# A change to a kernel

A Trainium2 kernel in raw Bass. Each change is traced through the code before it is run; then its result is given, and at the end why.

## The inputs

From the reference program:

~~~python
kernel_name = 'mk_seq_preln_d4_jaxref_r8_6b16f7'
~~~

The reference program's inputs, by name, type and shape:

~~~text
L0_attn_x: float32 [8, 512, 128]
L0_attn_Wq: float32 [128, 128]
L0_attn_Wk: float32 [128, 64]
L0_attn_Wv: float32 [128, 64]
L0_attn_memory: float32 [64, 64]
L0_attn_memory_norm: float32 [64]
L0_attn_memory_weight: float32 [1]
L0_ffn_gate_v: float32 [8, 128]
L0_ffn_gate_g: float32 [8]
L0_ffn_gate_b: float32 [8]
L0_ffn_w1_v: float32 [8, 512, 128]
L0_ffn_w1_g: float32 [8, 512]
L0_ffn_b1: float32 [8, 512]
L0_ffn_w2_v: float32 [8, 128, 512]
L0_ffn_w2_g: float32 [8, 128]
L0_ffn_b2: float32 [8, 128]
L1_attn_qK: float32 [128, 128]
L1_attn_qV: float32 [128, 128]
L1_attn_kK: float32 [128, 128]
L1_attn_kV: float32 [128, 128]
L1_attn_vK: float32 [128, 128]
L1_attn_vV: float32 [128, 128]
L1_attn_pK: float32 [128, 128]
L1_attn_pV: float32 [128, 128]
L1_attn_fK: float32 [512, 128]
L1_attn_fV: float32 [512, 128]
L1_ffn_Wg: float32 [128, 6]
L1_ffn_bg: float32 [6]
L1_ffn_W1: float32 [6, 128, 256]
L1_ffn_b1: float32 [6, 256]
L1_ffn_W2: float32 [6, 256, 128]
L1_ffn_b2: float32 [6, 128]
L2_attn_fw_in_w: float32 [512, 128]
L2_attn_fw_conv_w: float32 [256, 1, 4]
L2_attn_fw_conv_b: float32 [256]
L2_attn_fw_xproj_w: float32 [40, 256]
L2_attn_fw_dt_w: float32 [256, 8]
L2_attn_fw_dt_b: float32 [256]
L2_attn_fw_Alog: float32 [256, 16]
L2_attn_fw_Dp: float32 [256]
L2_attn_fw_out_w: float32 [128, 256]
L2_attn_bw_in_w: float32 [512, 128]
L2_attn_bw_conv_w: float32 [256, 1, 4]
L2_attn_bw_conv_b: float32 [256]
L2_attn_bw_xproj_w: float32 [40, 256]
L2_attn_bw_dt_w: float32 [256, 8]
L2_attn_bw_dt_b: float32 [256]
L2_attn_bw_Alog: float32 [256, 16]
L2_attn_bw_Dp: float32 [256]
L2_attn_bw_out_w: float32 [128, 256]
L2_attn_proj_w: float32 [128, 256]
L2_attn_proj_b: float32 [128]
L2_attn_ln_w: float32 [128]
L2_attn_ln_b: float32 [128]
L2_ffn_gate_W: float32 [128, 8]
L2_ffn_W1: float32 [8, 128, 64]
L2_ffn_b1: float32 [8, 64]
L2_ffn_W2: float32 [8, 64, 128]
L2_ffn_b2: float32 [8, 128]
L2_ffn_Ws1: float32 [128, 64]
L2_ffn_bs1: float32 [64]
L2_ffn_Ws2: float32 [64, 128]
L2_ffn_bs2: float32 [128]
L2_ffn_route_scale: float32 []
L3_attn_Wq: float32 [128, 128]
L3_attn_Wk: float32 [128, 128]
L3_attn_Wv: float32 [128, 128]
L3_ffn_gate_w: float32 [16, 128]
L3_ffn_expert_bias: float32 [16]
L3_ffn_w_gate: float32 [16, 128, 128]
L3_ffn_w_up: float32 [16, 128, 128]
L3_ffn_w_down: float32 [16, 128, 128]
L3_ffn_shared_gate_w: float32 [128, 128]
L3_ffn_shared_up_w: float32 [128, 128]
L3_ffn_shared_down_w: float32 [128, 128]
~~~

## The kernel

This version passes the check below. Parts that the changes do not touch are left out, as marked.

~~~python
from contextlib import ExitStack
import concourse.bass as bass
from concourse import mybir
F32 = mybir.dt.float32
BF16 = mybir.dt.bfloat16
ALU = mybir.AluOpType
ACT = mybir.ActivationFunctionType
AX = mybir.AxisListType
P = 128
NB = 8
L = 512
T = NB * L
NT = T // P
TC = L // P
# ... lines 15 to 23 left out
    def __init__(self, eng, sem, base=0):
        self.eng, self.sem, self.value = eng, sem, base
# ... lines 26 to 73 left out
def layer_norm(nc, S, src, dst, finish=None):
    call = S.ln_calls
# ... lines 76 to 80 left out
    base = NB * call
    with ExitStack() as ctx:
        sq = [ctx.enter_context(nc.sbuf_tensor(f"ln_sq{call}_{k}", [P, L], F32)) for k in range(2)]
        parts = ctx.enter_context(nc.sbuf_tensor(f"ln_parts{call}", [P, 96], F32))
        part = ctx.enter_context(nc.sbuf_tensor(f"ln_part{call}", [P, NT], BF16))
        rest = ctx.enter_context(nc.sbuf_tensor(f"ln_rest{call}", [P, NT], F32))
        rows = ctx.enter_context(nc.sbuf_tensor(f"ln_rows{call}", [96, P], BF16))
        std = ctx.enter_context(nc.sbuf_tensor(f"ln_std{call}", [P, NT], F32))
        v = ctx.enter_context(nc.sbuf_tensor(f"ln_v{call}", [P, NT], F32))
        rstd = ctx.enter_context(nc.sbuf_tensor(f"ln_rstd{call}", [P, NT], F32))
        mean = ctx.enter_context(nc.psum_tensor(f"ln_mean{call}", [P, 4, L], F32))
        spread = mean
        var = ctx.enter_context(nc.psum_tensor(f"ln_var{call}", [P, NT], F32))
        turned = ctx.enter_context(nc.psum_tensor(f"ln_turned{call}", [96, P], F32))
# ... lines 95 to 105 left out
        def _(pe):
# ... lines 107 to 127 left out
            pe.wait_ge(S.ln_rstd, call + 1)
            nc.tensor.transpose(turned[:, :], parts[:, :], S.ident[:, :]).then_inc(S.ln_turned, 1)
            pe.wait_ge(S.setup_step, 6)
            pe.wait_ge(S.ln_rows, call + 1)
# ... lines 132 to 138 left out
        def _(dve):
# ... lines 140 to 145 left out
            dve.wait_ge(S.ln_std, call + 1)
            chain = Chain(dve, S.ln_step, 8 * call)
# ... lines 148 to 160 left out
            dve.wait_ge(S.ln_turned, call + 1)
            nc.vector.tensor_copy(rows[:, :], turned[:, :]).then_inc(S.ln_rows, 1)
            with dve.Fori(0, NB) as c:
# ... lines 164 to 166 left out
                if finish is not None:
# ... lines 168 to 180 left out
        def _(pool):
            for buf in clears:
                nc.gpsimd.memset(buf[:, :], 0.0).then_inc(S.cleared, 1)
            if call == 0:
                build_selectors(nc, S, pool)
def gates(nc, S, f, h):
    E, EG, K, kind = f.E, f.EG, f.K, f.kind
    with ExitStack() as ctx:
# ... lines 189 to 207 left out
        def wide(col):
            return col[:, :].rearrange("p (t o) -> p t o", o=1).to_broadcast([P, NT, E])
# ... lines 210 to 212 left out
        def _(pe):
# ... lines 214 to 220 left out
            for c in range(NB):
                if c >= 2:
                    pe.wait_ge(f.turned_copied, c - 1)
                    if f.b2 is not None:
# ... lines 225 to 245 left out
        def _(dve):
# ... lines 247 to 253 left out
            elif kind == "sigmoid":
# ... lines 255 to 268 left out
            else:
                step(nc.vector.tensor_scalar(picked[:, :, :], rank[:, :, :], float(K), None, ALU.is_lt))
                if kind == "softmax":
                    step(nc.vector.tensor_reduce(top[:, :], key[:, :, :], AX.X, ALU.max))
                    nc.vector.tensor_tensor(score[:, :, :], key[:, :, :], wide(top),
# ... lines 274 to 280 left out
                step(nc.vector.tensor_tensor(gate[:, :, 0:E], picked[:, :, :], wide(total), ALU.mult))
# ... lines 282 to 291 left out
            if f.b2 is not None:
# ... lines 293 to 297 left out
def experts(nc, S, f, h):
    U, R, LAG = len(f.units), 4, 2
    gated = f.units[0].up is not None
# ... lines 301 to 308 left out
    with ExitStack() as ctx:
# ... lines 310 to 323 left out
        def _(pe):
            with pe.Fori(0, NB) as c:
                for step in range(U + LAG):
# ... lines 327 to 336 left out
                    if step >= LAG:
# ... lines 338 to 341 left out
                        nc.tensor.matmul(y[:, :], unit.w2, s[:, u % R, :], start=(u == 0),
                                         stop=(u == U - 1 and f.b2 is None)).then_inc(f.used, 1)
# ... lines 344 to 348 left out
                if f.b2 is not None:
# ... lines 350 to 352 left out
        def _(act):
            with act.Fori(0, NB) as c:
                for u, unit in enumerate(f.units):
# ... lines 356 to 358 left out
                    nc.scalar.activation(a[:, u % R, :], hid[:, slot, :], f.func,
                                         bias=unit.bias if unit.bias is not None else 0.0,
                                         scale=unit.scale if unit.scale is not None else 1.0).then_inc(f.activated, 1)
        @block.vector
        def _(dve):
# ... lines 364 to 374 left out
            with dve.Fori(0, NB) as c:
# ... lines 376 to 386 left out
                if f.b2 is not None:
                    dve.wait_ge(f.summed, c + 1)
                else:
                    dve.wait_ge(f.used, U * c + 2 * U)
                nc.vector.tensor_tensor(S.x[:, chunk(c)], S.x[:, chunk(c)], y[:, :], ALU.add).then_inc(f.added, 1)
def normalise_weights(nc, S, f):
    E, HT = f.E, 4
    with ExitStack() as ctx:
        sq = [ctx.enter_context(nc.sbuf_tensor(f"wn_sq{k}", [P, L], F32)) for k in range(2)]
        norm1 = ctx.enter_context(nc.sbuf_tensor("wn_norm1", [P, E * HT], F32))
        norm2 = ctx.enter_context(nc.sbuf_tensor("wn_norm2", [P, E * D], F32))
        normr = ctx.enter_context(nc.sbuf_tensor("wn_normr", [P, E], F32))
        ss1 = ctx.enter_context(nc.psum_tensor("wn_ss1", [P, L], F32))
        ss2 = ctx.enter_context(nc.psum_tensor("wn_ss2", [P, E * D], F32))
        ssr = ctx.enter_context(nc.psum_tensor("wn_ssr", [P, L], F32))
        block = ctx.enter_context(nc.Block())
        jobs = [f.w1[:, j * L:(j + 1) * L] for j in range(E)] + [f.w2[:, j * L:(j + 1) * L] for j in range(E)]
        @block.scalar
        def _(act):
            act.wait_ge(f.loaded, 16 * f.n_loads)
            for n, w in enumerate(jobs + [f.router]):
                if n >= 2:
                    act.wait_ge(f.wn_summed, n - 1)
                nc.scalar.activation(sq[n % 2][:, 0:w.shape[1]], w, ACT.Square).then_inc(f.wn_squared, 1)
            act.wait_ge(f.wn_summed, 2 * E + 1)
            nc.scalar.activation(norm1[:, :], ss1[:, 0:E * HT], ACT.Sqrt).then_inc(f.wn_rooted, 1)
            nc.scalar.activation(norm2[:, :], ss2[:, :], ACT.Sqrt).then_inc(f.wn_rooted, 1)
            nc.scalar.activation(normr[:, :], ssr[:, 0:E], ACT.Sqrt).then_inc(f.wn_rooted, 1)
        @block.tensor
        def _(pe):
            for n in range(2 * E + 1):
                pe.wait_ge(f.wn_squared, n + 1)
                if n < E:
                    for t in range(HT):
                        last = nc.tensor.matmul(ss1[:, n * HT + t:n * HT + t + 1], sq[n % 2][:, t * P:(t + 1) * P],
                                                S.ones[:, 0:1], start=True, stop=True)
                elif n < 2 * E:
                    e = n - E
                    for t in range(HT):
                        last = nc.tensor.matmul(ss2[:, e * D:(e + 1) * D], S.ones[:, :],
                                                sq[n % 2][:, t * D:(t + 1) * D], start=(t == 0), stop=(t == HT - 1))
                else:
                    last = nc.tensor.matmul(ssr[:, 0:E], S.ones[:, :], sq[n % 2][:, 0:E], start=True, stop=True)
                last.then_inc(f.wn_summed, 1)
        @block.vector
        def _(dve):
            step = Chain(dve, f.step)
            dve.wait_ge(f.wn_rooted, 3)
            for norm, gain in ((norm1, f.g1), (norm2, f.g2), (normr, f.router_gain)):
                step(nc.vector.tensor_scalar(norm[:, :], norm[:, :], 1e-12, None, ALU.max))
                step(nc.vector.reciprocal(norm[:, :], norm[:, :]))
                step(nc.vector.tensor_tensor(norm[:, :], norm[:, :], gain, ALU.mult))
            assert step.value == f.prep_steps - 1
            step(nc.vector.tensor_copy(f.scale1[:, :], norm1[:, :]))
            nc.vector.tensor_tensor(f.router, f.router, normr[:, :], ALU.mult).then_inc(f.prep_done, 1)
            w2 = f.w2[:, :].rearrange("p (e t d) -> p e t d", e=E, t=HT)
            nc.vector.tensor_tensor(w2, w2, norm2[:, :].rearrange("p (e o d) -> p e o d", e=E, o=1)
                                    .to_broadcast([P, E, HT, D]), ALU.mult).then_inc(f.prep_done, 1)
H, DH = 16, 8
ROWS = 9 * DH
MAX_AT = 96
MASKED = -1e30
BEHIND = 4
class Attention:
    pass
def new_attention(nc, S, name, KVH, causal):
    a = Attention()
    a.name, a.KVH, a.causal = name, KVH, causal
    a.scale = float(DH) ** -0.5
    a.q_rows = nc.dram_tensor(f"{name}_q_rows", (H, ROWS, T), BF16).ap()
    a.k_rows = nc.dram_tensor(f"{name}_k_rows", (KVH, ROWS, T), BF16).ap()
    a.v = nc.dram_tensor(f"{name}_v_rows", (T, KVH * DH), F32).ap()
    a.max_rows = nc.dram_tensor(f"{name}_max_rows", (2, 4, 12, L), BF16).ap()
    a.pv = nc.dram_tensor(f"{name}_pv_rows", (NB, 4, P, L), F32).ap()
    return a
def attention_semaphores(S):
    s, sem = State(), S.sem
    s.calls = 0
    s.stack = [[sem(f"at_stack{k}{g}") for g in range(4)] for k in range(2)]
    s.v_loaded = [sem("at_v0"), sem("at_v1")]
# ... lines 467 to 472 stand in the diff
    s.max_turned = sem("at_max_turned")
    s.max_parts = sem("at_max_parts")
    s.max_copied = sem("at_max_copied")
    s.max_step = sem("at_max_step")
    s.max_stored = sem("at_max_stored")
    s.max_loaded = [sem("at_max_l0"), sem("at_max_l1")]
    s.st_done = sem("at_st_done")
    s.exp_done = sem("at_exp_done")
    s.pv_done = sem("at_pv_done")
    s.evacuated = sem("at_evacuated")
    s.pv_stored = [sem("at_pv_s0"), sem("at_pv_s1")]
    s.step = sem("at_step")
    S.at = s
    S.setup_primes += [(s.maxed, 2), (s.exp_done, 2), (s.pv_done, 2), (s.evacuated, 2)]
def attend(nc, S, a):
    s, KVH, HK = S.at, a.KVH, H // a.KVH
    call = s.calls
    s.calls += 1
    with ExitStack() as ctx:
        def sb(name, shape, dt=F32):
            return ctx.enter_context(nc.sbuf_tensor(f"{a.name}_{name}", shape, dt))
        def ps(name, shape):
            return ctx.enter_context(nc.psum_tensor(f"{a.name}_{name}", shape, F32))
        q = [sb(f"q{k}", [P, H, L], BF16) for k in range(2)]
        kk = [sb(f"k{k}", [P, KVH, L], BF16) for k in range(2)]
        v_in = [sb(f"v_in{k}", [P, TC, KVH * DH]) for k in range(2)]
        v = [sb(f"v{k}", [P, TC, KVH, 32]) for k in range(2)]
        prob = [sb(f"prob{k}", [P, 4, 2 * L]) for k in range(2)]
        top = sb("top", [P, TC, H])
        max_rest = sb("max_rest", [P, TC, 4])
        max_part = sb("max_part", [P, TC, 4, 4], BF16)
        max_row = [sb(f"max_row{k}", [16, L], BF16) for k in range(2)]
        pv_sb = [sb(f"pv_sb{k}", [P, L]) for k in range(2)]
        if a.causal:
            mask_q = sb("mask_q", [P, P], BF16)
            mask_k = sb("mask_k", [P, P], BF16)
        st = ps("st", [P, 2, 2 * L])
        sc = ps("sc", [P, 2, L])
        pv = ps("pv", [P, 2, L])
        block = ctx.enter_context(nc.Block())
        if a.causal:
# ... lines 514 to 519 stand in the diff
            body(0, True, False, 0)
            body(1, True, True, 1)
            with eng.Fori(1, NB // 2) as i:
                for k in range(2):
                    body(2 * i + k, True, True, k)
            body(NB, False, True, 0)
        def waves(b, A, B):
            for w in range(8):
                if w < BEHIND:
                    yield w, (b - 1 if B else None), w + 8 - BEHIND, 1
                else:
                    yield w, (b if A else None), w - BEHIND, 0
        nB = call * NB
        @block.sync
# ... lines 534 to 540 stand in the diff
                alone(sp, S)
                sp.dma_start(q[k][0:ROWS, 4 * g:4 * g + 4, :],
                             a.q_rows[4 * g:4 * g + 4, :, chunk(b)].rearrange("h r n -> r h n")).then_inc(s.stack[k][g], 16)
                n = 4 // HK
                sp.dma_start(kk[k][0:ROWS, n * g:n * g + n, :],
                             a.k_rows[n * g:n * g + n, :, chunk(b)].rearrange("h r n -> r h n")).then_inc(s.stack[k][g], 16)
            def store(b, g):
                sp.wait_ge(s.evacuated, (nB + b) * 4 + g + 3)
                alone(sp, S)
                sp.dma_start(a.pv[bass.ds(b, 1), g].rearrange("o p n -> (o p) n"),
                             pv_sb[g % 2][:, :]).then_inc(s.pv_stored[g % 2], 16)
            def load_v(b, k, first=False):
                if not first:
                    sp.wait_ge(s.v_ready, nB + b - 1)
                alone(sp, S)
                sp.dma_start(v_in[k][:, :, :], a.v[chunk(b), :].rearrange("(t p) c -> p t c", p=P)
                             ).then_inc(s.v_loaded[k], 16)
            def body(b, A, B, k):
                first = isinstance(b, int) and b == 0
                last = isinstance(b, int) and b == NB - 1
                if A and not last:
                    for g in range(2):
                        load(b + 1, g, 1 - k, first=first)
                    load_v(b + 1, 1 - k, first=first)
                for g in range(1, 4):
                    if B:
                        store(b - 1, g)
                    if A and not last and g < 3:
                        load(b + 1, g + 1, 1 - k, first=first)
                if A:
                    store(b, 0)
# ... lines 572 to 577 stand in the diff
                for k in range(2):
                    body(2 * i + k, True, True, k)
            body(NB - 2, True, True, 0)
            body(NB - 1, True, True, 1)
            body(NB, False, True, 0)
            for k in range(2):
# ... lines 584 to 595 stand in the diff
            if a.causal:
                nc.gpsimd.memset(mask_q[:, :], 0.0).then_inc(s.step, 1)
                nc.gpsimd.memset(mask_k[:, :], 0.0).then_inc(s.step, 1)
                pool.wait_ge(s.step, 2 * call + 4)
                nc.gpsimd.affine_select(out=mask_q[:, :], in_=mask_q[:, :], compare_op=ALU.is_ge, fill=MASKED,
                                        base=0, pattern=[[-1, P]], channel_multiplier=1).then_inc(s.step, 1)
                nc.gpsimd.affine_select(out=mask_k[:, :], in_=mask_k[:, :], compare_op=ALU.is_ge, fill=MASKED,
                                        base=0, pattern=[[1, P]], channel_multiplier=-1).then_inc(s.step, 1)
            def split(b, g):
                most = top[:, :, 4 * g:4 * g + 4]
                pool.wait_ge(s.maxed, (nB + b) * 64 + 16 * g + 16 + 2)
                pool.wait_ge(s.max_turned, 4 * (nB + b) + g)
                alone(pool, S)
                chain = Chain(pool, s.max_step, 5 * (4 * (nB + b) + g) + call + 1)
                chain(nc.gpsimd.tensor_scalar(max_rest[:, :, :], most, -1.0, None, ALU.mult))
                alone(pool, S)
                chain(nc.gpsimd.tensor_copy(max_part[:, :, 0, :], max_rest[:, :, :]))
                alone(pool, S)
                chain(nc.gpsimd.tensor_tensor(max_rest[:, :, :], max_rest[:, :, :], max_part[:, :, 0, :], ALU.subtract))
                alone(pool, S)
                chain(nc.gpsimd.tensor_copy(max_part[:, :, 1, :], max_rest[:, :, :]))
                alone(pool, S)
                nc.gpsimd.tensor_tensor(max_part[:, :, 2, :], max_rest[:, :, :], max_part[:, :, 1, :], ALU.subtract
                                        ).then_inc(s.max_parts, 1)
                pool.sem_inc(s.max_step, 1)
            def body(b, A, B, k):
                if not A:
                    return
                pool.wait_ge(s.v_loaded[k], 16 * ((nB + b) // 2 + 1) if isinstance(b, int)
                             else 16 * (nB // 2) + 8 * (b - k) + 16)
                if not (isinstance(b, int) and b < 2):
                    pool.wait_ge(s.pv_done, (nB + b) * 8 - 6)
                alone(pool, S)
                nc.gpsimd.tensor_copy(v[k][:, :, :, 0:DH], v_in[k][:, :, :].rearrange("p t (h d) -> p t h d", d=DH)
                                      ).then_inc(s.v_ready, 1)
                for g in range(4):
                    split(b, g)
                    pool.wait_ge(s.max_copied, 4 * (nB + b) + g + 1)
                    alone(pool, S)
                    nc.gpsimd.dma_start(a.max_rows[k, g], max_row[g % 2][0:12, :]).then_inc(s.max_stored, 16)
                    pool.wait_ge(s.max_stored, 64 * (nB + b) + 16 * g + 16)
                    alone(pool, S)
                    nc.gpsimd.dma_start(q[k][MAX_AT:MAX_AT + 3, 4 * g:4 * g + 4, :].rearrange("r h n -> r (h n)"),
                                        a.max_rows[k, g].rearrange("(i h) n -> i (h n)", i=3)).then_inc(s.max_loaded[k], 16)
            steps(pool, body)
        @block.tensor
        def _(pe):
            if a.causal:
                pe.wait_ge(s.step, 2 * call + 6)
            def score_tile(b, n, t, k):
                pe.wait_ge(s.maxed, (nB + b) * 64 + 4 * n + t + 1)
                if t == 0 and n % 4 == 1 and not (isinstance(b, int) and b == 0 and call == 0 and n < 4):
                    pe.wait_ge(s.max_copied, 4 * (nB + b) + n // 4)
                if n % 4 == 0 and t == 0:
                    pe.wait_ge(s.stack[k][n // 4], 32 * ((nB + b) // 2 + 1) if isinstance(b, int)
                               else 16 * nB + 16 * (b - k) + 32)
                w = (t + 1) * P if a.causal else L
                last = nc.tensor.matmul(sc[:, t % 2, 0:w], q[k][0:MAX_AT, n, t * P:(t + 1) * P], kk[k][0:MAX_AT, n // HK, 0:w],
                                        start=True, stop=not a.causal)
                if a.causal:
                    last = nc.tensor.matmul(sc[:, t % 2, t * P:w], S.ident_b[:, :], mask_q[:, :], start=False, stop=True)
                last.then_inc(s.scored, 1)
            def scores_of_keys(bb, w, j, k):
                g, kp = w // 2, w % 2
                n = 4 * g + j
                if kp == 0 and j == 0:
                    pe.wait_ge(s.max_loaded[k], 64 * ((nB + bb) // 2) + 16 * g + 16 if isinstance(bb, int)
                               else 32 * nB + 32 * (bb - k) + 16 * g + 16)
                pe.wait_ge(s.exp_done, (nB + bb) * 32 + 4 * w + j + 1)
                for kt in range(2):
                    col, first, wide = SPAN[kp][kt]
                    key = (2 * kp + kt) * P
                    last = nc.tensor.matmul(st[:, j % 2, col:col + wide], kk[k][:, n // HK, key:key + P],
                                            q[k][:, n, first:first + wide], start=True, stop=not a.causal)
                    if a.causal:
# ... lines 671 to 692 stand in the diff
                pe.wait_ge(s.maxed, reduced)
                for t in range(TC):
                    last = nc.tensor.matmul(sc[0:16, 0, t * P:(t + 1) * P], max_part[:, t, :, :].rearrange("p i h -> p (i h)"),
                                            S.ident_b[:, :], start=True, stop=True)
                last.then_inc(s.max_turned, 1)
# ... lines 698 to 720 stand in the diff
                            if w > 0 and A:
                                turn(b, w // 2 - 1, (nB + b) * 64 + 8 * w + 2 + 1 + 2)
                            elif w == 0 and B:
                                turn(b - 1, 3, (nB + b) * 64 + (2 + 1 if A else 0) + 2)
            steps(pe, body)
        @block.scalar
        def _(act):
            def exps(bb, w):
                kp = w % 2
                act.wait_ge(s.pv_done, (nB + bb) * 8 + w + 1)
                for j in range(4):
                    act.wait_ge(s.st_done, (nB + bb) * 32 + 4 * w + j + 1)
                    nc.scalar.activation(prob[w % 2][:, j, 0:width(kp)], st[:, j % 2, 0:width(kp)], ACT.Exp,
                                         scale=a.scale).then_inc(s.exp_done, 1)
            def evacuate(bb, g):
                act.wait_ge(s.pv_done, (nB + bb) * 8 + 2 * g + 2 + 2)
                if not (isinstance(bb, int) and bb == 0 and call == 0 and g < 2):
                    act.wait_ge(s.pv_stored[g % 2], 32 * (nB + bb) + 16 * (g // 2))
                nc.scalar.activation(pv_sb[g % 2][:, :], pv[:, g % 2, :], ACT.Copy).then_inc(s.evacuated, 1)
            def body(b, A, B, k):
                for w, bb, wb, odd in waves(b, A, B):
                    if bb is not None:
                        exps(bb, wb)
                        if wb % 2 == 0 and wb > 0:
                            evacuate(bb, wb // 2 - 1)
                    if w == BEHIND and B:
                        evacuate(b - 1, 3)
            steps(act, body)
        @block.vector
        def _(dve):
            for k in range(2):
                for g in range(4):
                    n = KVH // 4
                    nc.vector.memset(kk[k][64:P, n * g:n * g + n, :], 1.0).then_inc(s.k_ready, 1)
            def copy_rows(b, g):
                dve.wait_ge(s.max_turned, 4 * (nB + b) + g + 1)
                if not (isinstance(b, int) and b == 0 and call == 0 and g < 2):
                    dve.wait_ge(s.max_stored, 16 * (4 * (nB + b) + g - 1))
                nc.vector.tensor_copy(max_row[g % 2][:, :], sc[0:16, 0, :]).then_inc(s.max_copied, 1)
            def body(b, A, B, k):
                if not A:
                    copy_rows(b - 1, 3)
                    return
                for n in range(H):
                    for t in range(TC):
                        w = (t + 1) * P if a.causal else L
                        dve.wait_ge(s.scored, (nB + b) * 64 + 4 * n + t + 1)
                        nc.vector.tensor_reduce(top[:, t, n:n + 1], sc[:, t % 2, 0:w], AX.X, ALU.max
                                                ).then_inc(s.maxed, 1)
                    if n % 4 == 0:
                        if n > 0:
                            copy_rows(b, n // 4 - 1)
                        elif B:
                            copy_rows(b - 1, 3)
            steps(dve, body)
def split3(chain, eng, src, rest, parts, between=lambda: None):
    chain(eng.tensor_copy(parts[:, 0, :], src))
    chain(eng.tensor_tensor(rest, src, parts[:, 0, :], ALU.subtract))
    between()
    chain(eng.tensor_copy(parts[:, 1, :], rest))
    return eng.tensor_tensor(parts[:, 2, :], rest, parts[:, 1, :], ALU.subtract)
def store_parts(sp, dst, c, parts, heads, of_q, sem):
    for i in range(3):
        for j in range(3):
            r = DH * (3 * i + j)
            sp.dma_start(dst[:, r:r + DH, chunk(c)], parts[:, i if of_q else j, :]).then_inc(sem, 16)
STORES = 16 * 19
def projection_semaphores(S):
    s, sem = State(), S.sem
    s.calls, s.q_steps = 0, 0
    s.h_copied = sem("pj_h")
    s.projected = sem("pj_projected")
    s.copied = sem("pj_copied")
    s.q_parts, s.k_parts = sem("pj_q_parts"), sem("pj_k_parts")
    s.q_step, s.k_step = sem("pj_q_step"), sem("pj_k_step")
    s.stored = [sem("pj_stored0"), sem("pj_stored1")]
    S.pj = s
    S.setup_primes += [(s.copied, 3), (s.q_parts, 2), (s.k_parts, 2), (s.stored[0], STORES), (s.stored[1], STORES)]
def layer0_project(nc, S, inp, a):
    s, sem = S.pj, S.sem
# ... lines 801 to 804 left out
    KV = a.KVH * DH
    with ExitStack() as ctx:
# ... lines 807 to 815 left out
        qp, kp = [sb(f"qp{k}", [P, 3, L], BF16) for k in range(2)], [sb(f"kp{k}", [KV, 3, L], BF16) for k in range(2)]
# ... lines 817 to 823 left out
        def _(sp):
# ... lines 825 to 833 left out
            with sp.Fori(0, NB // 2) as i:
                for k in range(2):
# ... lines 836 to 845 left out
                    store_parts(sp, a.k_rows, c, kp[k], a.KVH, False, s.stored[k])
# ... lines 847 to 897 left out
        def _(pool):
            with pool.Fori(0, NB // 2) as i:
                for k in range(2):
# ... lines 901 to 908 left out
                    split3(chain, nc.gpsimd, kf[k][:, :], k_rest[:, :], kp[k],
# ... lines 910 to 956 left out
def combine(nc, S, a, dst, weight=None):
    sem, nm = S.sem, a.name
# ... lines 959 to 961 left out
    with ExitStack() as ctx:
# ... lines 963 to 966 left out
        rows = a.pv.rearrange("b g (j r) n -> (b g j) r n", j=4)
# ... lines 968 to 991 left out
        def _(dve):
            dve.wait_ge(den_loaded, 16)
            nc.vector.reciprocal(den[:, :], den[:, :]).then_inc(inverse, 1)
            for b in range(NB):
# ... lines 996 to 998 left out
                if weight is None:
# ... lines 1000 to 1012 left out
    s, sem = State(), S.sem
# ... lines 1014 to 1026 left out
def pattention(nc, S, name, src, keys, values, groups, a=None, merge=None):
    s, pj = S.pt, S.pj
    call = s.calls
# ... lines 1030 to 1032 left out
    first = [sum(groups[:g]) for g in range(ng)]
    scale = float(D) ** -0.5
    c0, t0 = NB * call, NT * call
    if a is not None:
        pc, s0 = NB * pj.calls, 4 * STORES * pj.calls
        pj.calls += 1
    with ExitStack() as ctx:
# ... lines 1040 to 1044 left out
        prob = sb("prob", [P, 4, nt, P])
# ... lines 1046 to 1048 left out
        if a is not None:
            qf, kf, vf = ([sb(f"{n}f{k}", [P, L]) for k in range(2)] for n in "qkv")
            qp, kp = ([sb(f"{n}p{k}", [P, 3, L], BF16) for k in range(2)] for n in "qk")
# ... lines 1052 to 1058 left out
        if a is not None:
            @block.sync
            def _(sp):
                with sp.Fori(0, NB // 2) as i:
                    for k in range(2):
# ... lines 1064 to 1073 left out
                        store_parts(sp, a.k_rows, c, kp[k], a.KVH, False, pj.stored[k])
# ... lines 1075 to 1077 left out
        def _(pool):
# ... lines 1079 to 1082 left out
            def split_k(c, i, k):
# ... lines 1084 to 1087 left out
                split3(chain, nc.gpsimd, kf[k][:, :], k_rest[:, :], kp[k],
# ... lines 1089 to 1091 left out
            with pool.Fori(0, NB // 2 - 1) as i:
                for k in range(2):
                    copy_h(2 * i + 2 + k, k)
                    if a is not None:
                        split_k(2 * i + k, i, k)
            if a is not None:
# ... lines 1098 to 1100 left out
        def _(pe):
            if s.loaded_count:
                pe.wait_ge(s.loaded, s.loaded_count)
            with pe.Fori(0, NB // 2) as i:
                for u in range(10):
# ... lines 1106 to 1112 left out
                    if u >= 2:
# ... lines 1114 to 1116 left out
                        for n in range(nt):
                            last = nc.tensor.transpose(tp[:, v % 2, n * P:(n + 1) * P], prob[:, v % 4, n, :],
                                                       S.ident[:, :])
                        last.then_inc(s.turned, 1)
                        if v % 4 == 3:
# ... lines 1122 to 1124 left out
                            if a is not None:
# ... lines 1126 to 1143 left out
        def _(act):
            with act.Fori(0, NB // 2) as i:
                for u in range(10):
                    if u < 8:
                        act.wait_ge(s.negated, tile(i, u) + 1)
                        act.wait_ge(s.turned, tile(i, u) + 1)
                        for g in range(ng):
                            last = nc.scalar.activation(
                                prob[:, u % 4, first[g]:first[g] + groups[g], :],
                                sc[:, u % 2, first[g] * P:(first[g] + groups[g]) * P].rearrange("p (n m) -> p n m", m=P),
# ... lines 1154 to 1156 left out
                    if u >= 2:
# ... lines 1158 to 1165 left out
                        if v % 4 == 3 and a is not None:
# ... lines 1167 to 1177 left out
        def _(dve):
# ... lines 1179 to 1185 left out
            def norm(i, u):
# ... lines 1187 to 1189 left out
                for g in range(ng):
                    p = prob[:, u % 4, first[g]:first[g] + groups[g], :]
                    last = nc.vector.tensor_scalar(p, p, inv[:, u % 4, g:g + 1], None, ALU.mult)
                last.then_inc(s.normed, 1)
            with dve.Fori(0, NB // 2) as i:
                negate(i, 0)
                for u in range(8):
# ... lines 1197 to 1199 left out
                    if a is None and u == 7:
# ... lines 1201 to 1203 left out
                    if a is not None and u >= 6:
# ... lines 1205 to 1245 left out
def layer2_mamba(nc, S, inp):
    sem = S.sem
# ... lines 1248 to 1252 left out
    with ExitStack() as ctx:
# ... lines 1254 to 1257 left out
        with ExitStack() as inner:
# ... lines 1259 to 1337 left out
            def h_of(b, off=0, n=L):
                return S.h[:, bass.ds(b * L + off, n)]
# ... lines 1340 to 1395 left out
            def pe_unit(b, d, first, last_unit):
                U = 2 * b + d
                nb, nd = (b, 1) if d == 0 else (b + 1, 0)
                for n in range(STATES):
# ... lines 1400 to 1405 left out
                    elif not first:
                        pe_gate_sum(U - 1, 1 - d, STATES - LAG + n)
                    if n == 4 and not first:
                        nc.tensor.wait_ge(soft_read, 2 * U + 1)
                        pe_out(U - 1, 1 - d)
                    if n == 5 and not first and d == 0:
# ... lines 1412 to 1458 left out
            def act_unit(b, d, first, last_unit):
# ... lines 1460 to 1462 left out
                for n in range(STATES):
# ... lines 1464 to 1467 left out
                    if n == 6 and not first and d == 0:
# ... lines 1469 to 1534 left out
            def dve_unit(b, d, first, last_unit):
                U = 2 * b + d
                nd = 1 - d
                for n in range(STATES):
# ... lines 1539 to 1543 left out
                    if n == 2 and not first:
                        dve_gated(U - 1, nd)
                    if n == 4 and not first:
# ... lines 1547 to 1646 left out
def layer3_attention(nc, S, inp):
    sem = S.sem
    scale = float(D) ** -0.5
    with ExitStack() as ctx:
# ... lines 1651 to 1709 left out
        with ExitStack() as inner:
# ... lines 1711 to 1715 left out
            def over_batches(col, w):
                return col[:, 0:w].rearrange("p (o w) -> p o w", o=1).to_broadcast([P, NB, w])
# ... lines 1718 to 1791 left out
def new_mixture(S, name, kind, E, EG, K, func, units, factor=1.0, prep_steps=0):
    sem = S.sem
# ... lines 1794 to 1814 left out
    f.primes = [(s, units) for s in (f.activated, f.multiplied, f.scaled, f.used) if s is not None] + [(f.added, 1)]
# ... lines 1816 to 1822 left out
def load_b2(S, f, b2, src, E, shared=None):
    for part in range(3):
        load(S, f, b2[SELW * part:SELW * part + E, :], src)
        if shared is not None:
# ... lines 1827 to 1910 left out
def build(nc, inp, out, stages):
    S = State()
    with ExitStack() as ctx:
        def sb(name, shape, dt=F32):
            return ctx.enter_context(nc.sbuf_tensor(name, shape, dt))
        def sem(name):
            handle = nc.alloc_semaphore(name=name)
            handles.append(handle)
            return handle
        handles = []
        S.sem = sem
# ... lines 1922 to 1934 left out
        first = ExitStack()
        def sb_first(name, shape, dt=F32):
            return first.enter_context(nc.sbuf_tensor(name, shape, dt))
# ... lines 1938 to 1952 left out
        first.close()
# ... lines 1954 to 1971 left out
        last = ExitStack()
# ... lines 1973 to 2053 left out
~~~

## The check

Each version is built for the chip and then run in the instruction-level simulator with its race detector on. The run must end, and the outputs must be finite and agree with the reference within bounds. A version can fail by a data race, a semaphore race, a deadlock, NaN or inf, wrong values, a read of memory that it has not written, or a refusal by the build. The simulator fills memory that was never written with NaN and refuses most reads of bytes that still belong to an earlier tile.

## Change 1, to the kernel above

~~~diff
--- before.py
+++ after.py
@@ -467,6 +467,7 @@
     s.ready = sem("at_ready")
     s.q_ready = sem("at_q_ready")
     s.k_ready = sem("at_k_ready")
+    s.zeroed = sem("at_zeroed")
     s.v_ready = sem("at_v_ready")
     s.scored = sem("at_scored")
     s.maxed = sem("at_maxed")
@@ -514,6 +515,11 @@
             SPAN = [[(0, 0, L), (L, P, L - P)], [(0, 2 * P, 2 * P), (2 * P, 3 * P, P)]]
         else:
             SPAN = [[(0, 0, L), (L, 0, L)]] * 2
+        if a.causal:
+            PIECES = [[(0, 0, 2 * P), (0, 2 * P, 2 * P), (1, 0, P + P // 2), (1, P + P // 2, P + P // 2)],
+                      [(0, 0, P), (0, P, P), (1, 0, P)]]
+        else:
+            PIECES = [[(0, 0, 2 * P), (0, 2 * P, 2 * P), (1, 0, 2 * P), (1, 2 * P, 2 * P)]] * 2
         def width(kp):
             return sum(w for _, _, w in SPAN[kp])
         def steps(eng, body):
@@ -534,7 +540,8 @@
         def _(sp):
             def load(b, g, k, first=False):
                 if first:
-                    sp.wait_ge(s.q_ready, 8 * call + 4 * k + g + 1)
+                    if k == 0:
+                        sp.wait_ge(s.q_ready, 4 * call + g + 1)
                     sp.wait_ge(s.k_ready, 8 * call + 4 * k + g + 1)
                 else:
                     sp.wait_ge(s.st_done, (nB + b - 2) * 32 + 8 * g + 8)
@@ -572,6 +579,9 @@
             for g in range(4):
                 load(0, g, 0, first=True)
             load_v(0, 0, first=True)
+            for r in (ROWS, ROWS + 28):
+                sp.dma_start(q[1][r:r + 28, :, :], q[0][P - 28:P, :, :]).then_inc(s.zeroed, 16)
+            sp.wait_ge(s.zeroed, 32 * call + 32)
             body(0, True, False, 0)
             body(1, True, True, 1)
             with sp.Fori(1, NB // 2 - 1) as i:
@@ -584,12 +594,12 @@
                 sp.wait_ge(s.pv_stored[k], 16 * 2 * (nB + NB))
         @block.gpsimd
         def _(pool):
+            for g in range(4):
+                nc.gpsimd.memset(q[0][:, 4 * g:4 * g + 4, :], 0.0).then_inc(s.q_ready, 1)
+            nc.gpsimd.memset(max_part[:, :, :, :], 0.0).then_inc(s.max_step, 1)
             for k in range(2):
-                for g in range(4):
-                    nc.gpsimd.memset(q[k][:, 4 * g:4 * g + 4, :], 0.0).then_inc(s.q_ready, 1)
                 nc.gpsimd.memset(v[k][:, :, :, :], 0.0).then_inc(s.ready, 1)
             pool.wait_ge(s.ready, 2 * call + 2)
-            nc.gpsimd.memset(max_part[:, :, :, :], 0.0).then_inc(s.max_step, 1)
             pool.wait_ge(s.max_step, 5 * 4 * nB + call + 1)
             for k in range(2):
                 nc.gpsimd.memset(v[k][:, :, :, DH:DH + 1], 1.0).then_inc(s.step, 1)
@@ -671,22 +681,26 @@
                         last = nc.tensor.matmul(st[:, j % 2, col:col + P], S.ident_b[:, :], mask_k[:, :],
                                                 start=False, stop=True)
                 last.then_inc(s.st_done, 1)
-            def products(bb, w, k, kt):
+            def products(bb, w, k, piece):
                 g, kp = w // 2, w % 2
-                if kt == 0:
+                pieces = PIECES[kp]
+                if piece >= len(pieces):
+                    return
+                kt, off, wide = pieces[piece]
+                if piece == 0:
                     pe.wait_ge(s.exp_done, (nB + bb) * 32 + 4 * w + 4 + 2)
-                if kp == 0 and kt == 0:
-                    pe.wait_ge(s.evacuated, (nB + bb) * 4 + g + 1)
-                if w == 0 and kt == 0:
-                    pe.wait_ge(s.v_ready, nB + bb + 1)
-                col, first, wide = SPAN[kp][kt]
+                    if kp == 0:
+                        pe.wait_ge(s.evacuated, (nB + bb) * 4 + g + 1)
+                    if w == 0:
+                        pe.wait_ge(s.v_ready, nB + bb + 1)
+                col, first = SPAN[kp][kt][0] + off, SPAN[kp][kt][1] + off
                 for j in range(4):
-                    last = nc.tensor.matmul(pv[32 * j:32 * j + 32, g % 2, first:L],
+                    last = nc.tensor.matmul(pv[32 * j:32 * j + 32, g % 2, first:first + wide],
                                                 v[k][:, 2 * kp + kt, (4 * g + j) // HK, :],
                                                 prob[w % 2][:, j, col:col + wide], start=(kp == 0 and kt == 0),
                                                 stop=(kp == 1 and kt == 1), tile_position=(0, 32 * j),
                                                 skip_group_check=True)
-                if kt == 1:
+                if piece == len(pieces) - 1:
                     last.then_inc(s.pv_done, 1)
             def turn(b, g, reduced):
                 pe.wait_ge(s.max_parts, 4 * (nB + b) + g + 1)
@@ -698,23 +712,16 @@
             def body(b, A, B, k):
                 for w, bb, wb, odd in waves(b, A, B):
                     kb = k ^ odd
-                    def some_products(kt):
-                        if w == BEHIND:
-                            if B:
-                                products(b - 1, 7, k ^ 1, kt)
-                        elif bb is not None:
-                            products(bb, wb - 1, kb, kt)
                     for j in range(4):
                         if bb is not None:
                             scores_of_keys(bb, wb, j, kb)
-                        if j == 2 and w % 2 == 0:
-                            some_products(1)
                         if A:
                             score_tile(b, 2 * w + j // 2, 2 * j % 4, k)
-                        if j == 1:
-                            some_products(0)
-                        if j == 2 and w % 2 == 1:
-                            some_products(1)
+                        if w == BEHIND:
+                            if B:
+                                products(b - 1, 7, k ^ 1, j)
+                        elif bb is not None:
+                            products(bb, wb - 1, kb, j)
                         if A:
                             score_tile(b, 2 * w + j // 2, 2 * j % 4 + 1, k)
                         if j == 1 and w % 2 == 0:
~~~

### Trace

1. Hunks in diff order.
   - A semaphore `s.zeroed` is added.
   - `PIECES` is added: for each `kp`, triples (kt, offset, width).
   - `load(first=True)`: `q_ready` is awaited only for k == 0, at `4 * call + g + 1`.
   - SP prologue: two DMAs go from q[0][100:128] into q[1][72:100] and q[1][100:128], followed by a wait on `zeroed`.
   - Pool prologue: only q[0] is memset, in four steps. The `max_part` memset moves ahead of the `v` memsets.
   - `products`: it runs by piece, writing `pv` (bank g % 2, quadrants j), and `pv_done` moves to the last piece.
   - PE `body`: one piece per j, placed between the two score tiles.

2. Does q[1] have every row written before its first read? `ROWS` = 9 * 8 = 72. The copies use r = 72 and r = 100 with 28 rows each, so they cover 72..127. The stack load writes 0:72. The source rows 100..127 of q[0] lie outside the loads (0:72) and outside the max rows (96..98), so they hold only the memset zeros. SP reaches the copies after four `load(0, g, 0, first=True)` calls, which waited `q_ready` for 4*call+1 up to 4*call+4. The memsets add 4 per call, so all of q[0] is zero by then. Both sides of each copy are bf16 in SBUF with dim 0 as the partition, which is legal for a DMA.

3. Are the copies complete before readers and later writers of q[1]? Each adds 16, so a call adds 32, and the wait is `32 * call + 32`: 32 on call 0, 64 on call 1. The Trainium skill says only the full count proves that the data landed. Two DMAs share the semaphore here, but the threshold is their whole sum, so no partial fill can satisfy it. `load(1, g, 1)` is issued by SP after that wait, and `score_tile` reads q[1][0:96] after `s.stack[1]`. The Pool's write of q[1][96:99] for b = 1 follows `maxed` of block 1, which follows those scores. `scores_of_keys` reads all 128 rows after `max_loaded[1]`. The write-after-write on rows 96..98 is therefore ordered, and the removed k == 1 wait is replaced.

4. `max_part` memset: it adds 1 to `max_step`, and the next wait is `5 * 4 * nB + call + 1`, which is 1 on call 0 and 162 on call 1 (160 from the `split` calls, 1 old memset, 1 new). It matches. The buffer does not depend on `v`, and the `ready` wait of `2 * call + 2` still covers both `v` memsets before the 1.0 column is written. `q_ready` has no other printed waiter.

5. Waits and increments in `products`. Piece 0 keeps the `exp_done`, `evacuated` and `v_ready` waits under the same conditions. For kp = 1 causal there are three pieces; j = 3 returns early, and piece 2 carries `pv_done`. For four pieces, piece 3 carries it. That is one increment per wave, as before.

6. Can the earlier piece 0 deadlock? In wave wb at j = 0, PE waits for all four exps of wave wb-1. Exp 3 of that wave needs `st_done` from `scores_of_keys(bb, wb-1, 3, kb)`, already issued. It also needs `pv_done` at 8(nB+bb)+(wb-1)+1 with a prime of 2, which means products through wave wb-3, already issued. At w = 4, products of wave 7 of block b-1 need that wave's exps, issued in the earlier wave. The evacuation two groups back needs older products and the older store from the same `pv_sb`. No cycle forms.

7. Geometry of the pieces, causal.
   - kp = 0, kt = 0: SPAN (0, 0, 512) becomes columns 0..255 and 256..511.
   - kp = 0, kt = 1: SPAN (512, 128, 384) becomes 128..319 and 320..511, from prob columns 512..703 and 704..895.
   - kp = 1: (0, 256, 256) becomes 256..383 and 384..511, then kt = 1 gives 384..511.

   Coverage is exact. Non-causal: halves of each 512 span, also exact.

8. Flags. Does a split of the first key tile keep the sum? The line is `start=(kp == 0 and kt == 0)`, and pieces 0 and 1 of kp = 0 both have kt = 0. Both therefore start. `pv` is [P, 2, 512] F32, so `g % 2` selects one 2 KiB bank, and both halves lie in that bank. Take g = 0, j = 0, quadrant 0..31:
   - piece 0, start: clears the bits of bank × quadrant, writes 0..255, sets their bits.
   - piece 1, start: the Trainium skill's PSUM page gives the zero region as the whole bank on the quadrants written, so the bits of 0..255 are cleared although the data stays. It writes 256..511 and sets their bits.
   - piece 2, no start, causal columns 128..319: 128..255 have clear bits and are overwritten; 256..319 accumulate.
   - piece 3, columns 320..511: accumulates.

   Before the change, one start matmul of width 512 covered the bank, so every later matmul found set bits.

9. Does anything repair columns 128..255? In the causal case kp = 1 touches only 256..511, so these queries keep only keys 128..255 and lose keys 0..127. Columns 0..127 need only kt = 0 and stay right. In the non-causal case kt = 1 overwrites 0..255, so those queries lose key tile 0 and then accumulate tiles 2 and 3. The same happens for each j, g, block and the middle loop trips, because the order of pieces is fixed on PE.

10. NaN or finite? The column of `v` that holds 1.0 supplies the denominator from the same matmuls, so numerator and denominator lose the same keys. Query 128 still has key 128 in the causal case, so its denominator is positive. The output is a softmax over a truncated key set: finite and wrong for a quarter (causal) or half (non-causal) of each 512-query block. `skip_group_check=True` keeps the group check away.

11. Weighing. The q[1] copies, moved memset, semaphore counts and PE order all close. The second `start` in one bank and quadrant is certain on every schedule and raises no error, only wrong numbers. The forecast is that the run ends with finite outputs that miss the reference.

Verdict before the run: it gives wrong values (chance of passing: 5 in 100).

### Result

The version produced NaN or inf.

~~~text
NonfiniteError: a1_den has 623 nonfinite elements, 0.95062255859375%
~~~

## Trying a fix

Step 8: `start=(kp == 0 and kt == 0)` also holds for piece 1. The lost keys likely explain the 623 nonfinite `a1_den` elements: sums lacking the maximum's key can underflow to 0, whose reciprocal is inf. Only piece 0 may start; its clear already makes piece 1 overwrite.

~~~diff
--- before.py
+++ after.py
@@ -698,5 +698,5 @@
                     last = nc.tensor.matmul(pv[32 * j:32 * j + 32, g % 2, first:first + wide],
                                                 v[k][:, 2 * kp + kt, (4 * g + j) // HK, :],
-                                                prob[w % 2][:, j, col:col + wide], start=(kp == 0 and kt == 0),
+                                                prob[w % 2][:, j, col:col + wide], start=(kp == 0 and piece == 0),
                                                 stop=(kp == 1 and kt == 1), tile_position=(0, 32 * j),
                                                 skip_group_check=True)
~~~

Piece 0 clears the bank on each quadrant and writes columns 0..255; piece 1 finds clear bits in 256..511 and overwrites; every later piece then accumulates. No wait or count moves. The remaining risk is a second fault hidden behind the nonfinite values, such as a race report around the `q[1]` copies, but steps 3, 5 and 6 hold, so a pass is likely. Chance of passing: 90 in 100.

The patched version passed the check.

The run confirms that a start flag on piece 0 alone lets the check pass; the patched version was not run on a chip. It cures the fault and gives up no part of the change: the pieces, their places and all waits stay. It does not show that a zero sum made the inf, since no run prints the sums and the lines that load `den` are left out. The moved memset and the `q[1]` copies passed together, not singly.

## Why change 1 failed

The rule that decides the case is in the Trainium skill's PSUM page: a first matmul clears the written-bits of the whole 2 KiB bank on the quadrants it writes, whichever columns it covers. Before the change, one start matmul per quadrant covered all 512 columns of its bank, so no finished column lost its bit. By the same page a chip would lose these sums too, without an error.

The trace in hindsight. Steps 8 and 9 found the fault, and their column ranges hold on recount. Step 10 went wrong: "Query 128 still has key 128 in the causal case, so its denominator is positive." It assumed that an exponential stays above zero in fp32. `top` is reduced over every visible key, and `split` negates it into the query rows, so the surviving keys are measured against a maximum whose own key may be lost. A score far enough below it gives exactly 0, and the printed `reciprocal` of `den` turns a zero sum into inf.

Step 10's "finite and wrong" holds only for queries whose remaining sum stays above zero. Step 11 carried it into "The forecast is that the run ends with finite outputs".

To carry over. When a first matmul is split along its columns inside one PSUM bank and quadrant, and later matmuls without the start flag still have to add to those columns, check that no piece after the first one issued carries the start flag. If softmax terms are lost while the maximum still covers them, follow the denominator to its reciprocal and allow for underflow to zero before calling the result finite.
